# A change to a kernel

A Trainium2 kernel in raw Bass for eight cores. Each change is traced through the code before it is run; then its result is given, and at the end why.

## The inputs

From the reference program:

~~~python
kernel_name = 'mk_seq_preln_d1_jaxref_1024_51de8e'
def setup_inputs(seed: int = 0):
    np.random.seed(seed)
    _w = jnp.asarray
    def _L0_attn_setup():
        import jax, jax.numpy as jnp
        import numpy as np
        B, T, D = (1, 2048, 1024)
        H = 16
        HD = D // H
        WINDOW = 128
        NEG = -10000000000.0
        def _mask(t):
            i = jnp.arange(t)[:, None]
            j = jnp.arange(t)[None, :]
            return ((j <= i) & (j >= i - WINDOW)).astype(jnp.float32)
        def _genetic_fitness(g):
            t = g.shape[2]
            dot = jnp.einsum('bhid,bhjd->bhij', g, g)
            nrm = jnp.linalg.norm(g, axis=-1)
            corr = dot / (nrm[..., :, None] * nrm[..., None, :] + 1e-08)
            corr = jnp.nan_to_num(corr, nan=0.0, posinf=1.0, neginf=-1.0)
            m = _mask(t)[None, None]
            corr = corr * m
            corr = (corr + 1.0) / 2.0
            gene_means = jnp.mean(corr, axis=3)
            denom = gene_means + 0.5
            sum_inv = jnp.sum(1.0 / denom, axis=2, keepdims=True)
            gene_fitness = 1.0 / (denom * sum_inv)
            weighted = corr * gene_fitness[..., None]
            masked = weighted * m + (1.0 - m) * NEG
            return jax.nn.softmax(masked, axis=-1)
        key = jax.random.key(seed)
        ks = jax.random.split(key, 7)
        s = 1.0 / np.sqrt(D)
        return {'x': jax.random.normal(ks[0], (B, T, D), jnp.float32), 'Wg': jax.random.normal(ks[1], (D, D), jnp.float32) * s, 'bg': jax.random.normal(ks[2], (D,), jnp.float32) * 0.01, 'Wv': jax.random.normal(ks[3], (D, D), jnp.float32) * s, 'bv': jax.random.normal(ks[4], (D,), jnp.float32) * 0.01, 'Wo': jax.random.normal(ks[5], (D, D), jnp.float32) * s, 'bo': jax.random.normal(ks[6], (D,), jnp.float32) * 0.01}
    _L0_attn_in = _L0_attn_setup()
    def _L0_ffn_setup():
        import jax, jax.numpy as jnp
        import numpy as np
        import math
        BETA = 0.9
        THRESHOLD = 1.0
        NUM_STEPS = 5
        ALPHA = 2.0
        @jax.custom_vjp
        def spike_fn(u):
            return (u > 0).astype(u.dtype)
        def _spike_fwd(u):
            return (spike_fn(u), u)
        def _spike_bwd(u, g):
            s = jnp.pi / 2.0 * ALPHA * u
            return (g * (ALPHA / 2.0) / (1.0 + s * s),)
        spike_fn.defvjp(_spike_fwd, _spike_bwd)
        key = jax.random.key(seed)
        k1, k2, k3 = jax.random.split(key, 3)
        n_embd = 1024
        x = jax.random.normal(k1, (4, 2048, n_embd), dtype=jnp.float32)
        W_fc = jax.random.normal(k2, (4 * n_embd, n_embd), dtype=jnp.float32) / math.sqrt(n_embd)
        W_proj = jax.random.normal(k3, (n_embd, 4 * n_embd), dtype=jnp.float32) / math.sqrt(4 * n_embd)
        return {'x': x, 'W_fc': W_fc, 'W_proj': W_proj}
    _L0_ffn_in = _L0_ffn_setup()
    _d = {
        "L0_attn_x": _L0_attn_in["x"],
        "L0_attn_Wg": _L0_attn_in["Wg"],
        "L0_attn_bg": _L0_attn_in["bg"],
        "L0_attn_Wv": _L0_attn_in["Wv"],
        "L0_attn_bv": _L0_attn_in["bv"],
        "L0_attn_Wo": _L0_attn_in["Wo"],
        "L0_attn_bo": _L0_attn_in["bo"],
        "L0_ffn_W_fc": _L0_ffn_in["W_fc"],
        "L0_ffn_W_proj": _L0_ffn_in["W_proj"],
    }
    _x0 = _d["L0_attn_x"]
    _d["L0_attn_x"] = jax.random.normal(jax.random.fold_in(jax.random.key(seed), 1), (8, 2048, 1024), dtype=_x0.dtype)
    del _x0
    return _d
~~~

## The kernel

This version passes the check below. Parts that the changes do not touch are left out, as marked.

~~~python
import contextlib
import numpy as np
import ml_dtypes
import concourse.bass as bass
import concourse.mybir as mybir
F32 = mybir.dt.float32
BF16 = mybir.dt.bfloat16
AF = mybir.ActivationFunctionType
ALU = mybir.AluOpType
AX = mybir.AxisListType.X
T, D, H, HD, FF = 2048, 1024, 16, 64, 4096
NT = T // 128
NC = D // 128
NF = FF // 128
BLK = 12288
NX = 7
ND = 32
BETA, THRESHOLD, NUM_STEPS = 0.9, 1.0, 5
CONST_VALS = [0.0, 1.0, 1e-8, 1e-5]
def spike_count(y):
    one, beta = np.float32(THRESHOLD), np.float32(BETA)
    mem, n = np.float32(0.0), 0
    for _ in range(NUM_STEPS):
        reset = np.float32(1.0) if mem - one > 0 else np.float32(0.0)
        mem = np.float32(np.float32(np.float32(beta * mem) + y) - reset * one)
        n += 1 if mem - one > 0 else 0
    return n
def spike_thresholds():
    found = []
    for k in range(1, NUM_STEPS + 1):
        lo, hi = 0, int(np.float32(4.0).view(np.int32))
        while hi - lo > 1:
            mid = (lo + hi) // 2
            if spike_count(np.int32(mid).view(np.float32)) >= k:
                hi = mid
            else:
                lo = mid
        found.append(float(np.int32(lo).view(np.float32)))
    return found
def build_core():
    nc = bass.Bass("TRN2", target_bir_lowering=False)
    xin = nc.dram_tensor("xin", [T, D], F32, kind="ExternalInput")
    wgT = nc.dram_tensor("wgT", [D, D], F32, kind="ExternalInput")
    wvT = nc.dram_tensor("wvT", [D, D], F32, kind="ExternalInput")
    woT = nc.dram_tensor("woT", [D, D], F32, kind="ExternalInput")
    wfcT = nc.dram_tensor("wfcT", [D, FF], F32, kind="ExternalInput")
    wprojT = nc.dram_tensor("wprojT", [FF, D], F32, kind="ExternalInput")
    bgo = nc.dram_tensor("bgo", [2, D], F32, kind="ExternalInput")
    bvp = nc.dram_tensor("bvp", [128, NC], F32, kind="ExternalInput")
    identb = nc.dram_tensor("identb", [128, 128], BF16, kind="ExternalInput")
    onesf = nc.dram_tensor("onesf", [128, 128], F32, kind="ExternalInput")
    onesb = nc.dram_tensor("onesb", [128, 64], BF16, kind="ExternalInput")
    w64 = nc.dram_tensor("w64", [128, 128], BF16, kind="ExternalInput")
    band = nc.dram_tensor("band", [128, 1024], BF16, kind="ExternalInput")
    constsI = nc.dram_tensor("constsI", [128, 4], F32, kind="ExternalInput")
    out = nc.dram_tensor("out", [T, D], F32, kind="ExternalOutput")
    x2d = nc.dram_tensor("x2d", [T, D], F32)
    xtd = nc.dram_tensor("xtd", [NT, 128, D], BF16)
    es = contextlib.ExitStack()
    def sem(name):
        return es.enter_context(nc.semaphore("sem_" + name))
    KB = 1024
    base = (nc.sbuf_base + 63) // 64 * 64
    def at(name, off, n, dt):
        return nc.alloc_sbuf_tensor_at(name, [128, n], dt, offset=base + off)
# ... lines 66 to 115 left out
    w += 4 * KB
    xnT = [at(f"xnT{i if i < 2 else i + 2}", w + 2 * KB * i, 1024, BF16) for i in range(5)]
    xnT = xnT[:2] + xnTc + xnT[2:]
    w += 10 * KB
# ... lines 120 to 139 left out
    x2.append(x2c)
    x2r = [at(f"x2r{i}", w + 4 * KB * i, 1024, F32) for i in range(2)]
    w += 8 * KB
    rec = at("rec", w + 2 * KB, 512, F32)
    x2n = at("x2n", w + 4 * KB, 1024, BF16)
    xt2 = [at(f"xt2{i}", w + 6 * KB * i, 1024, BF16) for i in range(2)]
    ob = [at(f"ob{i}", w + 2 * KB * i, 512, F32) for i in range(3)]
    cnt = [at(f"cnt{i}", w + 6 * KB + KB * i, 512, BF16) for i in range(2)]
    w += 8 * KB
    xT2a = at("xT2a", w, 4096, BF16)
    xT2 = [xT2a, xT2b]
    esb = contextlib.ExitStack()
    psT = [esb.enter_context(nc.psum_tensor(f"psT{i}", [128, 1024], BF16)) for i in range(2)]
    esb.close()
    ps = es.enter_context(nc.psum_tensor("ps", [128, 4096], F32))
    def bank(k, n=1):
        return ps[:, 512 * k:512 * (k + n)]
    SB = [6, 2]
    FB = [6, 7, 2, 3]
    YB = [4, 0]
# ... lines 160 to 179 left out
    s_is, s_sm, s_scl, s_cm, s_cv = sem("is"), sem("sm"), sem("scl"), sem("cm"), sem("cv")
    s_S, s_e, s_m = sem("S"), sem("e"), sem("m")
# ... lines 182 to 189 left out
    s_xT2 = {b: sem(f"xT2{b}") for b in range(1, 4)}
    s_F, s_r, s_h = sem("F"), sem("r"), sem("h")
    s_pj, s_y, s_c, s_o = sem("pj"), sem("y"), sem("c"), sem("o")
    s_x2r = [sem("x2r0"), sem("x2r1")]
    s_out = [sem(f"out{i}") for i in range(3)]
    for i, v in enumerate(CONST_VALS):
        nc.const_aps.register(F32, v, con_sb[:, i:i + 1])
    CST = [(onesb_sb, onesb), (bvp_sb, bvp), (w64_sb, w64)]
    N_CST = 16 * (1 + len(CST))
    TH = spike_thresholds()
    def gT(t, c, r0, n=1):
        a = BLK * (t // 4) + 512 * c + 128 * (t % 4)
        return R1[r0:r0 + 64, a:a + 128 * n]
    def g2T(t, c, r0, n=1):
        a = BLK * (t // 4) + 4096 + 512 * c + 128 * (t % 4)
        return R1[r0:r0 + 64, a:a + 128 * n]
    def turned(t, second):
        a = BLK * (t // 4) + (4096 if second else 0)
        return R1[:, a:a + 4096].rearrange("p (c q) -> p c q", c=NC)[
            :, :, 128 * (t % 4):128 * (t % 4) + 128]
    def vtile(t):
        a = BLK * (t // 4) + 8192 + 1024 * (t % 4)
        return R1[:, a:a + 1024]
    def by_head(tensor, off, row):
        return bass.AP(tensor, off, [[row, 128], [1, H], [0, HD]])
    def heads(ap):
        return ap.rearrange("p (h d) -> p h d", h=H)
    def wfc(k, f):
        src, kk = (wfcA, k) if k < 4 else (wfcB, k - 4)
        return src[:, 4096 * kk + 128 * f:4096 * kk + 128 * f + 128]
    def wproj(f, nh):
        for src, f0, f1 in ((wpA, 0, 8), (wpB, 8, 20), (wpC, 20, 28), (wpD, 28, 32)):
            if f0 <= f < f1:
                return src[:, 1024 * (f - f0) + 512 * nh:1024 * (f - f0) + 512 * nh + 512]
    def hid(f):
        return hA[:, 512 * f:512 * f + 512] if f < 24 else hB[:, 512 * (f - 24):512 * (f - 23)]
    def scores(u):
        ap = bank(SB[u % 2], 2).rearrange("p (a k) -> p a k", a=2)
        return ap[:, :, 128:512] if u < 8 else ap
    def shares(tensor, u):
        ap = tensor[:].rearrange("p (a k) -> p a k", a=2)
        return ap[:, :, 128:512] if u < 8 else ap
    def x_tile(t):
        return xe[t - 2] if 2 <= t < 6 else xa[t % 2]
    def wait_x(engine, t):
        if 2 <= t < 6:
            engine.wait_ge(s_xe[t - 2], 16)
        else:
            engine.wait_ge(s_x[t % 2], 16 * (t // 2 + 1 if t < 2 else t // 2 - 1))
    def gene_bank(t, nh):
        return (1, 4)[nh] if t == 1 else 2 + nh
    def gene_count(t, nh):
        return {(0, 0): 1, (1, 0): 2, (0, 1): 3}.get((t, nh), 2 * t + nh + 1)
    V_ORDER = [(v, 0) for v in range(4)] + [(v, 1) for v in range(4)] + \
        [(v, nh) for v in range(4, NT - 3) for nh in range(2)]
    V_BEHIND = [0, 0, 0, 2, 3, 2, 1, 2, 2, 1, 2, 2, 1, 2, 2, 2]
    V_UNTIL = [sum(V_BEHIND[:t + 1]) for t in range(NT)]
    def values_at(t):
        return range(V_UNTIL[t] - V_BEHIND[t], V_UNTIL[t])
    def v_done(v):
        return V_ORDER.index((v, 1)) + 1
    def value_bank(i):
        return 4 + i % 2
    def wait_turned(engine, t, second):
        if second:
            engine.wait_ge(s_tg2[t % 2], 16 * (t // 2 + 1))
        else:
            engine.wait_ge(s_tg[t % 3], 16 * (t // 3 + 1))
    X2_AT = [tt % 3 for tt in range(12)] + [0, 1, 0, 1]
    def x2_stores(tt):
        return 16 * X2_AT[:tt + 1].count(X2_AT[tt])
    NB = 2 * (NT - 1) + 9 + 1
    def o_chunk(d):
        return d - 5 if 0 <= d - 5 < 2 * NT else None
    def x2_chunk(d):
        return d - 6 if 0 <= d - 6 < 2 * NT else None
    def at_step(d, first):
        return (d - first) // 2 if d >= first and (d - first) % 2 == 0 and \
            (d - first) // 2 < NT else None
    def early_f(d):
        return [2 * (d - ND), 2 * (d - ND) + 1] if d >= ND else []
    N_EARLY = 2 * (NB - ND)
    def sync_program(sp):
        sp.dma_start(out=xa[0][:], in_=xin[0:128, :]).then_inc(s_x[0], 16)
        sp.dma_start(out=con_sb[:], in_=constsI[:]).then_inc(s_con, 16)
        sp.dma_start(out=ident_sb[:], in_=identb[:]).then_inc(s_id, 16)
        sp.dma_start(out=bgB[0:1, :], in_=bgo[0:1, :]).then_inc(s_bg, 16)
        sp.dma_start(out=onesf_sb[:], in_=onesf[:]).then_inc(s_bg, 16)
        sp.dma_start(out=xa[1][:], in_=xin[128:256, :]).then_inc(s_x[1], 16)
        sp.wait_ge(s_wg[0], 16)
        sp.dma_start(out=xe[0][:], in_=xin[256:384, :]).then_inc(s_xe[0], 16)
        sp.dma_start(out=band_sb[:, 0:256], in_=band[:, 0:256]).then_inc(s_bd, 16)
        sp.wait_ge(s_wg[1], 16)
        sp.dma_start(out=xe[1][:], in_=xin[384:512, :]).then_inc(s_xe[1], 16)
        def load_x(t):
            sp.wait_ge(s_xn, t - 1)
            sp.dma_start(out=x_tile(t)[:], in_=xin[128 * t:128 * (t + 1), :]
                         ).then_inc(s_xe[t - 2] if t < 6 else s_x[t % 2], 16)
        load_x(4)
        for t in range(2, NT + 2):
            if t < 5:
                load_x(t + 3)
            elif 5 < t < NT - 2:
                load_x(t + 2)
            if t == 6:
                sp.dma_start(out=band_sb[:, 256:1024], in_=band[:, 256:1024]).then_inc(s_cst, 16)
                for dst, src in CST:
                    sp.dma_start(out=dst[:], in_=src[:]).then_inc(s_cst, 16)
            if t == 8:
                sp.dma_start(out=bo_sb[:], in_=bass.AP(bgo, D, [[0, 128], [1, D]])
                             ).then_inc(s_bo, 16)
            if 2 <= t <= NT + 1:
                q = t - 2
                sp.wait_ge(s_gh, q + 1)
                sp.dma_start_transpose(out=turned(q, False), in_=ghat[q % 3][:]
                                       ).then_inc(s_tg[q % 3], 16)
            if t >= 3:
                q = t - 3
                sp.wait_ge(s_g2, q + 1)
                sp.dma_start_transpose(out=turned(q, True), in_=gh2[q % 2][:]
                                       ).then_inc(s_tg2[q % 2], 16)
        sp.wait_ge(s_g2, NT)
        sp.dma_start_transpose(out=turned(NT - 1, True), in_=gh2[(NT - 1) % 2][:]
                               ).then_inc(s_tg2[(NT - 1) % 2], 16)
        def load_xr(tt):
            if tt >= 2:
                sp.wait_ge(s_x2, 2 * tt - 2)
            sp.dma_start(out=xr[tt % 2][:], in_=xin[128 * tt:128 * (tt + 1), :]
                         ).then_inc(s_xr[tt % 2], 16)
        def load_xT2(b):
            for i in range(2):
                sp.wait_ge(s_xst[i], 16 * 2 * b)
            if b >= 2:
                sp.wait_ge(s_F, NF * (b - 1))
            sp.dma_start(out=xT2[b % 2][:].rearrange("p (t k) -> p t k", t=4),
                         in_=xtd[4 * b:4 * b + 4, :, :].rearrange("t p k -> p t k")
                         ).then_inc(s_xT2[b], 16)
        def load_x2r(tt):
            if tt >= 2:
                sp.wait_ge(s_o, 2 * tt - 2)
            sp.wait_ge(s_x2st[X2_AT[tt]], x2_stores(tt))
            sp.dma_start(out=x2r[tt % 2][:], in_=x2d[128 * tt:128 * (tt + 1), :]
                         ).then_inc(s_x2r[tt % 2], 16)
        def store_xt(tt):
            sp.wait_ge(s_xt2, tt + 1)
            sp.dma_start(out=xtd[tt, :, :], in_=xt2[tt % 2][:]).then_inc(s_xst[tt % 2], 16)
        sp.wait_ge(s_V, 2 * NT - 4)
        sp.wait_ge(s_inv, NT)
        for t in range(NT - 3, NT):
            wait_turned(sp, t, False)
        for t in range(NT - 2, NT):
            wait_turned(sp, t, True)
        load_xr(0)
        load_xr(1)
        for tt in range(NT):
            sp.wait_ge(s_x2, 2 * tt + 2)
            if tt + 2 < NT:
                load_xr(tt + 2)
            sp.dma_start(out=x2d[128 * tt:128 * (tt + 1), :], in_=x2[X2_AT[tt]][:]
                         ).then_inc(s_x2st[X2_AT[tt]], 16)
            if tt - 1 >= 4:
                store_xt(tt - 1)
        store_xt(NT - 1)
        load_xT2(1)
        sp.wait_ge(s_x2n, NT)
        for tt in range(11, NT):
            sp.wait_ge(s_x2st[X2_AT[tt]], x2_stores(tt))
        load_x2r(0)
        load_x2r(1)
        for tt in range(NT):
            if tt % 4 == 0 and tt // 4 + 2 < 4:
                load_xT2(tt // 4 + 2)
            for nh in range(2):
                n = 2 * tt + nh
                sp.wait_ge(s_o, n + 1)
                sp.dma_start(out=out[128 * tt:128 * (tt + 1), 512 * nh:512 * nh + 512],
                             in_=ob[n % 3][:]).then_inc(s_out[n % 3], 16)
            if tt + 2 < NT:
                load_x2r(tt + 2)
        for i in range(3):
            sp.wait_ge(s_out[i], 16 * len(range(i, 2 * NT, 3)))
    def gpsimd_program(gp):
        def load_cols(dst, src, nh, s):
            gp.dma_start(out=dst[:].rearrange("p (c d) -> p c d", c=NC)[:, :, 512 * nh:512 * nh + 512],
                         in_=src[:].rearrange("(c p) d -> p c d", p=128)[:, :, 512 * nh:512 * nh + 512]
                         ).then_inc(s, 16)
        for nh in range(2):
            load_cols(wg_sb, wgT, nh, s_wg[nh])
        gp.wait_ge(s_wg[1], 16)
        load_cols(wv_sb, wvT, 0, s_wv[0])
        gp.wait_ge(s_bd, 16)
        wait_x(gp, 3)
        wait_x(gp, 4)
        load_cols(wv_sb, wvT, 1, s_wv[1])
        def load_wfc(k):
            dst = wfcA[:, 4096 * k:4096 * (k + 1)] if k < 4 else wfcB[:, 4096 * (k - 4):4096 * (k - 3)]
            gp.dma_start(out=dst, in_=wfcT[128 * k:128 * (k + 1), :]).then_inc(s_wfc, 16)
        for t in range(NT):
            if t == NT - 1:
                gp.wait_ge(s_G, 2 * NT)
                load_wfc(0)
                load_wfc(1)
            if 5 <= t < 13:
                c = t - 5
                gp.dma_start(out=wo_sb[:, 1024 * c:1024 * c + 1024],
                             in_=woT[128 * c:128 * c + 128, :]).then_inc(s_wo, 16)
            gp.wait_ge(s_inv, t + 1)
            gp.wait_ge(s_gh, min(t + 2, NT))
            if t >= 2:
                wait_turned(gp, t - 2, True)
            gp.tensor_tensor(heads(gh2[t % 2][:]), heads(ghat[t % 3][:]),
                             by_head(inv_sb, H * t, 256), ALU.mult).then_inc(s_g2, 1)
        gp.wait_ge(s_PV, 4)
        gp.wait_ge(s_Vh, 4)
        load_wfc(2)
        gp.wait_ge(s_PV, 8)
        load_wfc(3)
        gp.wait_ge(s_PV, 12)
        load_wfc(4)
        gp.wait_ge(s_PV, 15)
        load_wfc(5)
        gp.wait_ge(s_PV, 18)
        load_wfc(6)
        gp.wait_ge(s_PV, 21)
        load_wfc(7)
        def load_wproj(dst, f0, f1, s):
            gp.dma_start(out=dst[:].rearrange("p (j d) -> p j d", d=1024),
                         in_=wprojT[128 * f0:128 * f1, :].rearrange("(j p) d -> p j d", p=128)
                         ).then_inc(s, 16)
        gp.wait_ge(s_PV, 28)
        load_wproj(wpA, 0, 8, s_wp[0])
        load_wproj(wpB, 8, 20, s_wp[1])
        gp.wait_ge(s_O, 2 * NT)
        load_wproj(wpC, 20, 28, s_wp[2])
        load_wproj(wpD, 28, 32, s_wp[3])
    def tensor_program(te):
        def turn(dst, src):
            for c in range(NC):
                mm = te.transpose(dst[:, 128 * c:128 * c + 128], src[:, 128 * c:128 * c + 128],
                                  ident_sb[:])
            return mm
        def turn_x(t):
            te.wait_ge(s_xn, t + 1)
            if t > 0:
                te.wait_ge(s_xT, t)
            turn(psT[0], xn[t % 2]).then_inc(s_trx, 1)
        def value_half(v, nh, at_bank):
            for k in range(NC):
                mm = te.matmul(bank(at_bank), xnT[v % NX][:, 128 * k:128 * k + 128],
                               wv_sb[:, 1024 * k + 512 * nh:1024 * k + 512 * nh + 512],
                               start=(k == 0), stop=(k == NC - 1))
            return mm
        def values(i):
            v, nh = V_ORDER[i]
            if v == 0:
                te.wait_ge(s_wv[nh], 16)
            if i == 0:
                te.wait_ge(s_g, 4)
            if i >= 2:
                te.wait_ge(s_vev, i - 1)
            value_half(v, nh, value_bank(i)).then_inc(s_V, 1)
        def last_values(v, nh):
            if v == NT - 3 and nh == 0:
                te.wait_ge(s_cv, 2)
            elif v == NT - 2:
                te.wait_ge(s_vev, 2 * NT - 5 + nh)
            elif v == NT - 1:
                te.wait_ge(s_vh, nh + 1)
            value_half(v, nh, nh).then_inc(s_Vh if v >= NT - 2 else s_V, 1)
        def genes(t, nh):
            if nh == 0:
# ... lines 461 to 469 left out
            for k in range(NC):
                mm = te.matmul(bank(gene_bank(t, nh)), xnT[t % NX][:, 128 * k:128 * k + 128],
                               wg_sb[:, 1024 * k + 512 * nh:1024 * k + 512 * nh + 512],
                               start=(k == 0), stop=(k == NC - 1))
            mm.then_inc(s_G, 1)
        def window(q):
            te.wait_ge(s_gh, q + 1)
            if q == 0:
                te.wait_ge(s_bs, 1)
            for nh in range(2):
                if q > 0:
                    te.wait_ge(s_pw, 2 * q - 1 + nh)
                    te.matmul(bank(6 + nh), bandm[:, 0:128],
                              ghat[(q - 1) % 3][:, 512 * nh:512 * nh + 512],
                              start=True, stop=False)
                te.matmul(bank(6 + nh), bandm[:, 128:256],
                          ghat[q % 3][:, 512 * nh:512 * nh + 512],
                          start=(q == 0), stop=True).then_inc(s_W, 1)
# ... lines 488 to 490 left out
        for nh in range(2):
            mm = te.matmul(bank(4 + nh), onesf_sb[0:1, :], bgB[0:1, 512 * nh:512 * nh + 512],
                           start=True, stop=True)
        mm.then_inc(s_bm, 1)
        def constant_row(nh):
            if nh == 0:
                te.wait_ge(s_xT, NT)
                te.wait_ge(s_bvr, 1)
                te.wait_ge(s_wo, 16 * NC)
            for c in range(NC):
                mm = te.matmul(bank(nh), bvrep[:, 128 * c:128 * c + 128],
                               wo_sb[:, 1024 * c + 512 * nh:1024 * c + 512 * nh + 512],
                               start=(c == 0), stop=(c == NC - 1))
            mm.then_inc(s_cm, 1)
        genes(0, 0)
        turn_x(1)
# ... lines 507 to 551 left out
        def score(u):
# ... lines 553 to 566 left out
            if qa > 0:
                for a in range(2):
                    te.matmul(bank(b0 + a)[:, 0:128], gT(qa - 1, p, 64 * a), g2T(qa, p, 64 * a),
                              start=True, stop=True)
            for a in range(2):
                te.matmul(bank(b0 + a)[:, 128:384], gT(qa, p, 64 * a), g2T(qa, p, 64 * a, 2),
                          start=True, stop=True)
            for a in range(2):
                mm = te.matmul(bank(b0 + a)[:, 384:512], gT(qa + 1, p, 64 * a),
                               g2T(qa + 1, p, 64 * a), start=True, stop=True)
            mm.then_inc(s_S, 1)
        def weigh(d, what, dst, s):
            for k in range(2):
# ... lines 580 to 583 left out
                def lhs(t, a):
                    if what == "ones":
                        return onesb_sb[:]
                    return vtile(t)[:, 128 * p + 64 * a:128 * p + 64 * a + 64]
# ... lines 588 to 593 left out
                        te.matmul(dst[64 * a:64 * a + 64, c0:c0 + 128], lhs(qa - 1, a),
                                  e[:, 512 * a:512 * a + 128], start=False, stop=False,
                                  tile_position=(0, 64 * a))
                for a in range(2):
                    mm = te.matmul(dst[64 * a:64 * a + 64, c0 + 128:c0 + 256], lhs(qa + 1, a),
                                   e[:, 512 * a + 384:512 * a + 512], start=False, stop=True,
                                   tile_position=(0, 64 * a))
            mm.then_inc(s, 1)
        def first_matrix(F):
            b, f = F // NF, F % NF
            if F == 0:
                te.wait_ge(s_wfc, 16 * NC)
            if f == 0:
                if b == 0:
                    te.wait_ge(s_xt2, 4)
                else:
                    te.wait_ge(s_xT2[b], 16)
            if F >= 4:
                te.wait_ge(s_r, F - 3)
            elif F == 0:
                te.wait_ge(s_e, 2 * ND)
            for k in range(NC):
                if b == 0:
                    rhs = xT2a[:, 512 * k:512 * k + 512]
                else:
                    rhs = xT2[b % 2][:].rearrange("p (t k q) -> p t k q", t=4, k=NC)[:, :, k, :]
                mm = te.matmul(bank(FB[F % 4]), wfc(k, f), rhs, start=(k == 0),
                               stop=(k == NC - 1))
            mm.then_inc(s_F, 1)
        def second_matrix(b):
            for tti in range(4):
                tt = 4 * b + tti
                y0 = YB[tt % 2]
                if tt == 0:
                    te.wait_ge(s_pv, ND)
                    te.wait_ge(s_ln, ND)
                if tt == 1:
                    te.wait_ge(s_x2, 2 * NT)
                    te.wait_ge(s_xt2, NT)
                if tt >= 2:
                    te.wait_ge(s_y, 2 * tt - 2)
                order = [(f, nh) for f in range(NF) for nh in range(2)]
                if tt == NT - 1:
                    order = [(f, nh) for nh in range(2) for f in range(NF)]
                for f, nh in order:
                    if tti == 0 and nh == 0:
                        te.wait_ge(s_h, NF * b + f + 1)
                    if tt == 0 and nh == 0 and f in (0, 8, 20, 28):
                        te.wait_ge(s_wp[(0, 8, 20, 28).index(f)], 16)
                    mm = te.matmul(bank(y0 + nh), hid(f)[:, 128 * tti:128 * tti + 128],
                                   wproj(f, nh), start=(f == 0), stop=(f == NF - 1))
                    if f == NF - 1:
                        mm.then_inc(s_pj, 1)
        score(0)
        score(1)
        last_values(NT - 3, 1)
        for d in range(NB):
            oc = o_chunk(d)
            if oc is not None:
                tt, nh = oc // 2, oc % 2
                g = tt // 2
                te.wait_ge(s_pv, 4 * (g + 1))
                if tt > 0:
                    te.wait_ge(s_x2, 2 * tt - 1 + nh)
                else:
                    te.wait_ge(s_ch, 2)
                    te.wait_ge(s_vh, 3 + nh)
                if nh == 1 and tt >= 2:
                    te.wait_ge(s_xt2, tt - 1)
                te.matmul(bank(nh), w64_sb[:], cvh[:, 512 * nh:512 * nh + 512], start=True,
                          stop=False)
                for c in range(NC):
                    mm = te.matmul(bank(nh),
                                   pvT[g % 2][:, 256 * c + 128 * (tt % 2):256 * c + 128 * (tt % 2) + 128],
                                   wo_sb[:, 1024 * c + 512 * nh:1024 * c + 512 * nh + 512],
                                   start=False, stop=(c == NC - 1))
                mm.then_inc(s_O, 1)
            if d < ND and 2 * d + 2 < 2 * ND:
                score(2 * d + 2)
            tt = at_step(d, 9)
            if tt is not None:
                te.wait_ge(s_x2n, tt + 1)
                te.wait_ge(s_x2, min(2 * NT, 2 * tt + 4))
                turn(psT[1], x2n).then_inc(s_t2, 1)
            if d < ND:
                if 2 * d + 3 < 2 * ND:
# ... lines 680 to 683 left out
                if d > 0:
                    te.wait_ge(s_ln, d)
                else:
                    te.wait_ge(s_vev, 2 * NT - 6)
                if d == 1:
                    te.wait_ge(s_vev, 2 * NT - 4)
                weigh(d, "ones", bank(5), s_den)
                if d > 0:
                    te.wait_ge(s_pv, d)
                weigh(d, "v", bank(4), s_PV)
            for f in early_f(d):
                first_matrix(f)
        for b in range(4):
            for f in range(NF):
                if b > 0 or f >= N_EARLY:
                    first_matrix(NF * b + f)
            second_matrix(b)
    def vector_program(ve):
        def stats(t):
            src = x_tile(t)
            wait_x(ve, t)
            if t >= 2:
                ve.wait_ge(s_mv, t - 1)
            for i in range(2):
                ve.bn_stats(st6[t % 2][:, 6 * i:6 * i + 6], src[:, 512 * i:512 * i + 512]
                            ).then_inc(s_bn, 1)
            ve.wait_ge(s_bn, 2 * t + 2)
            ve.bn_aggr(mv[:, 2 * (t % 4):2 * (t % 4) + 2], st6[t % 2][:]).then_inc(s_mv, 1)
        def shift(t):
            m = mv[:, 2 * (t % 4):2 * (t % 4) + 1]
            ve.wait_ge(s_rs, t + 1)
            ve.scalar_tensor_tensor(m, m, -1.0, rstd[:, t % 4:t % 4 + 1], ALU.mult, ALU.mult
                                    ).then_inc(s_nm, 1)
        stats(0)
# ... lines 718 to 720 left out
        def added(t, nh):
            ve.wait_ge(s_G, gene_count(t, nh))
            if t >= 2:
                ve.wait_ge(s_sq, t - 1)
                ve.wait_ge(s_gh, t - 1)
            ve.tensor_tensor(g_sb[t % 2][:, 512 * nh:512 * nh + 512], bank(gene_bank(t, nh)),
                             bgB[:, 512 * nh:512 * nh + 512], ALU.add).then_inc(s_g, 1)
        def lengths(t):
            ve.wait_ge(s_sq, t + 1)
            ve.tensor_reduce(ssq[:, 16 * (t % 2):16 * (t % 2) + 16], heads(gsq[:]), AX, ALU.add
                             ).then_inc(s_ssq, 1)
        def unit_genes(t):
            ve.wait_ge(s_rq, t + 1)
            if t >= 3:
                ve.wait_ge(s_W, 2 * (t - 1))
                ve.wait_ge(s_g2, t - 2)
                wait_turned(ve, t - 3, False)
            ve.tensor_tensor(heads(ghat[t % 3][:]), heads(g_sb[t % 2][:]),
                             by_head(rq, 16 * (t % 2), 32), ALU.mult).then_inc(s_gh, 1)
        def products(q):
            for nh in range(2):
                ve.wait_ge(s_W, 2 * q + nh + 1)
                ve.wait_ge(s_ge, q)
                ve.tensor_tensor(prod[:, 512 * nh:512 * nh + 512], bank(6 + nh),
                                 ghat[q % 3][:, 512 * nh:512 * nh + 512], ALU.mult
                                 ).then_inc(s_pw, 1)
        def summed(q):
            ve.wait_ge(s_pw, 2 * q + 2)
            if q >= 2:
                ve.wait_ge(s_inv, q - 1)
            ve.tensor_reduce(gene[:, 16 * (q % 2):16 * (q % 2) + 16], heads(prod[:]), AX, ALU.add
                             ).then_inc(s_ge, 1)
        ve.wait_ge(s_bb, 1)
# ... lines 754 to 762 left out
        ve.wait_ge(s_bd, 16)
        ve.tensor_scalar(bandm[:], band_sb[:, 0:256], 1.0 / (2 * T), None, ALU.mult
                         ).then_inc(s_bs, 1)
        unit_genes(0)
# ... lines 767 to 811 left out
        for nh in range(2):
            ve.wait_ge(s_cm, nh + 1)
            if nh == 0:
                ve.wait_ge(s_V, v_done(NT - 5))
            ve.tensor_tensor(cvec[:, 512 * nh:512 * nh + 512], bank(nh),
                             bo_sb[:, 512 * nh:512 * nh + 512], ALU.add).then_inc(s_cv, 1)
        ve.wait_ge(s_is, 1)
        ve.tensor_reduce(isum[:], ps[:, 512 * 6:512 * 6 + 256].rearrange("p (t h) -> p h t", h=H),
                         AX, ALU.add).then_inc(s_sm, 1)
        ve.wait_ge(s_sm, 1)
        ve.reciprocal(irec[:], isum[:]).then_inc(s_sm, 1)
        ve.wait_ge(s_sm, 2)
        for a in range(2):
            ve.tensor_scalar(scale2[64 * a:64 * a + 64, :],
                             irec[64 * a:64 * a + 64, :].rearrange("p (c a) -> p a c", a=2)[:, a, :],
                             0.5, None, ALU.mult).then_inc(s_sm, 1)
        ve.wait_ge(s_sm, 4)
        def scaled(u):
            g, p = u // 8, u % 8
            if g % 2 == 0 and u < 2 * ND:
                if p == 0:
                    for t in range(2 * g, 2 * g + 4):
                        wait_turned(ve, t, False)
                a = BLK * (g // 2) + 512 * p
                ve.tensor_scalar(R1[:, a:a + 512], R1[:, a:a + 512], scale2[:, p:p + 1], None,
                                 ALU.mult).then_inc(s_scl, 1)
        for u in range(4):
            scaled(u)
        def masked(u):
            ve.wait_ge(s_e, u + 1)
            e = shares(e_sb[u % 4], u)
            ve.tensor_tensor(e, e, shares(band_sb, u), ALU.mult).then_inc(s_m, 1)
        def squared(F):
            b, f = F // NF, F % NF
            ve.wait_ge(s_r, F + 1)
            if f == 0 and b > 0:
                ve.wait_ge(s_pj, 8 * b)
            ve.tensor_tensor(hid(f), frb[F % 3][:], frb[F % 3][:], ALU.mult).then_inc(s_h, 1)
        for d in range(NB):
            if d < ND:
# ... lines 852 to 855 left out
            oc = x2_chunk(d)
            if oc is not None:
                tt, nh = oc // 2, oc % 2
                ve.wait_ge(s_O, oc + 1)
                ve.wait_ge(s_xr[tt % 2], 16 * (tt // 2 + 1))
                if tt >= 3:
                    ve.wait_ge(s_x2st[X2_AT[tt]], x2_stores(tt) - 16)
                ve.tensor_tensor(x2[X2_AT[tt]][:, 512 * nh:512 * nh + 512], bank(nh),
                                 xr[tt % 2][:, 512 * nh:512 * nh + 512], ALU.add).then_inc(s_x2, 1)
            for f in early_f(d - 1):
                squared(f)
            if 0 < d <= ND:
# ... lines 868 to 870 left out
                    ve.wait_ge(s_V, 2 * NT - 4)
                elif q == 4:
                    ve.wait_ge(s_Vh, 4)
                ve.wait_ge(s_rec, q + 1)
                ve.wait_ge(s_PV, q + 1)
                if g >= 2 and q % 4 == 0:
                    ve.wait_ge(s_O, 4 * (g - 1))
                ve.tensor_tensor(pvT[g % 2][:, 512 * (q % 4):512 * (q % 4) + 512], bank(4), rec[:],
                                 ALU.mult).then_inc(s_pv, 1)
            if 1 <= d <= 4:
                n = d - 1
                ve.wait_ge(s_Vh, n + 1)
                ve.wait_ge(s_cv, 2)
                ve.tensor_copy(vtile(NT - 2 + n // 2)[:, 512 * (n % 2):512 * (n % 2) + 512],
                               bank(n % 2)).then_inc(s_vh, 1)
            if d == 2:
                ve.tensor_copy(cvh[:], cvec[:]).then_inc(s_ch, 1)
            if d == 3:
                ve.wait_ge(s_ch, 1)
                ve.tensor_tensor(cvh[64:128, :], cvec[64:128, :], cvh[64:128, :], ALU.subtract
                                 ).then_inc(s_ch, 1)
            tt = at_step(d, 7)
            if tt is not None:
                ve.wait_ge(s_x2, 2 * tt + 2)
                if tt >= 2:
                    ve.wait_ge(s_mv2, tt - 1)
                else:
                    ve.wait_ge(s_mv, NT)
                for i in range(2):
                    ve.bn_stats(st6[tt % 2][:, 6 * i:6 * i + 6], x2[X2_AT[tt]][:, 512 * i:512 * i + 512]
                                ).then_inc(s_bn2, 1)
                ve.wait_ge(s_bn2, 2 * tt + 2)
                ve.bn_aggr(mv[:, 2 * (tt % 4):2 * (tt % 4) + 2], st6[tt % 2][:]).then_inc(s_mv2, 1)
            tt = at_step(d, 8)
            if tt is not None:
                ve.wait_ge(s_rs2, tt + 1)
                if tt > 0:
                    ve.wait_ge(s_t2, tt)
                ve.tensor_scalar(x2n[:], x2[X2_AT[tt]][:], mv[:, 2 * (tt % 4):2 * (tt % 4) + 1],
                                 rstd[:, tt % 4:tt % 4 + 1], ALU.subtract, ALU.mult
                                 ).then_inc(s_x2n, 1)
        def spikes(tt, nh):
            n = 2 * tt + nh
            y = bank(YB[tt % 2] + nh)
            ve.wait_ge(s_pj, n + 1)
            ve.tensor_scalar(cnt[n % 2][:], y, TH[0], None, ALU.is_gt).then_inc(s_c, 1)
            for k in range(1, NUM_STEPS):
                ve.wait_ge(s_c, 4 * n + k)
                if k == 1 and n > 0:
                    ve.wait_ge(s_o, n)
                op = ve.scalar_tensor_tensor(cnt[(n + k) % 2][:], y, TH[k], cnt[(n + k - 1) % 2][:],
                                             ALU.is_gt, ALU.add)
                op.then_inc(s_c if k < NUM_STEPS - 1 else s_y, 1)
            ve.wait_ge(s_y, n + 1)
            ve.wait_ge(s_x2r[tt % 2], 16 * (tt // 2 + 1))
            if n >= 3:
                ve.wait_ge(s_out[n % 3], 16 * (n // 3))
            ve.scalar_tensor_tensor(ob[n % 3][:], cnt[(n + NUM_STEPS - 1) % 2][:], 1.0 / NUM_STEPS,
                                    x2r[tt % 2][:, 512 * nh:512 * nh + 512], ALU.mult, ALU.add
                                    ).then_inc(s_o, 1)
        for f in early_f(NB - 1):
            squared(f)
        for b in range(4):
            for f in range(NF):
                if b > 0 or f >= N_EARLY:
                    squared(NF * b + f)
            if b == 0:
                for i in range(2):
                    ve.wait_ge(s_xst[i], 16 * 6)
                ve.wait_ge(s_t2, NT)
            for tti in range(4):
                for nh in range(2):
                    spikes(4 * b + tti, nh)
    def scalar_program(sc):
        sc.wait_ge(s_con, 16)
        def rstd_of(t, s_in, s_mid, s_done):
            sc.wait_ge(s_in, t + 1)
            sc.activation(lnv[:, t % 4:t % 4 + 1], mv[:, 2 * (t % 4) + 1:2 * (t % 4) + 2], AF.Ln,
                          bias=1e-5).then_inc(s_mid, 1)
            sc.wait_ge(s_mid, t + 1)
            sc.activation(rstd[:, t % 4:t % 4 + 1], lnv[:, t % 4:t % 4 + 1], AF.Exp, scale=-0.5
                          ).then_inc(s_done, 1)
        def out_x(t):
            sc.wait_ge(s_trx, t + 1)
            if t >= NX:
                sc.wait_ge(s_V, v_done(t - NX))
            sc.activation(xnT[t % NX][:], psT[0][:], AF.Identity).then_inc(s_xT, 1)
        def out_v(i):
            v, nh = V_ORDER[i]
            sc.wait_ge(s_V, i + 1)
            sc.activation(vtile(v)[:, 512 * nh:512 * nh + 512], bank(value_bank(i)),
                          AF.Identity).then_inc(s_vev, 1)
        def normed(t):
            sc.wait_ge(s_nm, t + 1)
            if t >= 2:
                sc.wait_ge(s_trx, t - 1)
            sc.activation(xn[t % 2][:], x_tile(t)[:], AF.Identity,
                          bias=mv[:, 2 * (t % 4):2 * (t % 4) + 1], scale=rstd[:, t % 4:t % 4 + 1]
                          ).then_inc(s_xn, 1)
        rstd_of(0, s_mv, s_lv, s_rs)
        normed(0)
        out_x(0)
        sc.wait_ge(s_bm, 1)
        sc.activation(bgB[:], bank(4, 2), AF.Identity).then_inc(s_bb, 1)
        rstd_of(1, s_mv, s_lv, s_rs)
        normed(1)
        def unit(t):
            sc.wait_ge(s_ssq, t + 1)
            sc.activation(lnq[:], ssq[:, 16 * (t % 2):16 * (t % 2) + 16], AF.Ln, bias=1e-8
                          ).then_inc(s_lq, 1)
            sc.wait_ge(s_lq, t + 1)
            sc.activation(rq[:, 16 * (t % 2):16 * (t % 2) + 16], lnq[:], AF.Exp, scale=-0.5
                          ).then_inc(s_rq, 1)
        def inverse(q):
            ln = lni[:, 16 * (q % 2):16 * (q % 2) + 16]
            sc.wait_ge(s_ge, q + 1)
            sc.activation(ln, gene[:, 16 * (q % 2):16 * (q % 2) + 16], AF.Ln, bias=1.0
                          ).then_inc(s_li, 1)
            sc.wait_ge(s_li, q + 1)
            sc.activation(inv_sb[:, H * q:H * (q + 1)], ln, AF.Exp, scale=-1.0
                          ).then_inc(s_inv, 1)
        def squares(t):
            sc.wait_ge(s_g, 4 if t == 1 else 2 * t + 2 if t else 3)
            if t > 0:
                sc.wait_ge(s_ssq, t)
            sc.activation(gsq[:], g_sb[t % 2][:], AF.Square).then_inc(s_sq, 1)
# ... lines 997 to 1045 left out
        def last_v(nh):
            sc.wait_ge(s_V, 2 * (NT - 3) + nh + 1)
            sc.activation(vtile(NT - 3)[:, 512 * nh:512 * nh + 512], bank(nh), AF.Identity
                          ).then_inc(s_vev, 1)
        def exps(u):
            sc.wait_ge(s_S, u + 1)
            if u == 0:
                sc.wait_ge(s_xn, NT)
            if u >= 4:
                sc.wait_ge(s_PV, u // 2 - 1)
            sc.activation(shares(e_sb[u % 4], u), scores(u), AF.Exp).then_inc(s_e, 1)
        def relu(F):
            sc.wait_ge(s_F, F + 1)
            if F == 0:
                sc.wait_ge(s_x2st[2], x2_stores(11))
            if F >= 3:
                sc.wait_ge(s_h, F - 2)
            sc.activation(frb[F % 3][:], bank(FB[F % 4]), AF.Relu).then_inc(s_r, 1)
        def out_t(tt):
            sc.wait_ge(s_t2, tt + 1)
            if tt < 4:
                dst = xT2a[:].rearrange("p (c q) -> p c q", c=NC)[:, :, 128 * tt:128 * tt + 128]
                sc.activation(dst, psT[1][:].rearrange("p (c q) -> p c q", c=NC), AF.Identity
                              ).then_inc(s_xt2, 1)
            else:
                if tt >= 6:
                    sc.wait_ge(s_xst[tt % 2], 16 * ((tt - 4) // 2))
                sc.activation(xt2[tt % 2][:], psT[1][:], AF.Identity).then_inc(s_xt2, 1)
        for d in range(NB):
            if d < ND:
                exps(2 * d)
                if at_step(d, 10) is not None:
                    out_t(at_step(d, 10))
                exps(2 * d + 1)
# ... lines 1080 to 1082 left out
            if 0 < d <= ND:
                q = d - 1
                sc.wait_ge(s_den, q + 1)
                if q > 0:
                    sc.wait_ge(s_pv, q)
                else:
                    sc.wait_ge(s_inv, NT)
                    for t in range(NT - 3, NT):
                        wait_turned(sc, t, False)
                    sc.wait_ge(s_g2, NT)
                sc.activation(rec[:], bank(5), AF.Ln).then_inc(s_ln, 1)
                sc.wait_ge(s_ln, q + 1)
                sc.activation(rec[:], rec[:], AF.Exp, scale=-1.0).then_inc(s_rec, 1)
            tt = at_step(d, 8)
            if tt is not None:
                rstd_of(tt, s_mv2, s_lv2, s_rs2)
            if d >= ND - 1 and at_step(d, 9) is not None:
                out_t(at_step(d, 9))
            for f in early_f(d):
                relu(f)
        for F in range(N_EARLY, 4 * NF):
            relu(F)
    block = es.enter_context(nc.Block())
# ... lines 1106 to 1111 left out
def prep_inputs(xb, Wg, bg, Wv, bv, Wo, bo, W_fc, W_proj):
    bf = ml_dtypes.bfloat16
    f32 = np.float32
    j = np.arange(128)[:, None]
    i = np.arange(128)[None, :]
    band = np.concatenate([i <= j, i >= j], axis=1).astype(f32)
    return {
# ... lines 1119 to 1130 left out
        "band": np.tile(band, (1, 4)).astype(bf),
        "constsI": np.tile(np.array([CONST_VALS], dtype=f32), (128, 1)),
# ... lines 1133 to 1151 left out
~~~

## The check

Each version is built for the chip and then run in the instruction-level simulator with its race detector on. The run must end, and the outputs must be finite and agree with the reference within bounds. A version can fail by a data race, a semaphore race, a deadlock, NaN or inf, wrong values, a read of memory that it has not written, or a refusal by the build. The simulator fills memory that was never written with NaN and refuses most reads of bytes that still belong to an earlier tile. The race detector takes semaphore waits and drains, with what follows from them, as order. Queue order serves between TensorE's matmuls and transposes, except in the row-tile case below; on another engine it does not order a compute instruction's write after an earlier compute instruction's read, whatever the distance. It also counts as data races, when nothing orders them, two engines on one PSUM bank and 32-partition quadrant, reads included; two matmuls from different row tiles of one tiling mode into one bank and quadrant; and two Pool instructions in which different Q7 cores both read or both write the same 16 partitions, the cores being counted from each operand's start partition. A wait on an engine's compute instruction covers its earlier compute instructions. Most reads of SBUF or PSUM bytes last written under another tensor's name are refused, padding included.

## Change 1, to the kernel above

~~~diff
--- before.py
+++ after.py
@@ -269,6 +269,11 @@
     def early_f(d):
         return [2 * (d - ND), 2 * (d - ND) + 1] if d >= ND else []
     N_EARLY = 2 * (NB - ND)
+    N_PART = 2 * NT + 1
+    def part(n):
+        if n < 2 * NT - 1:
+            return n // 2, n % 2, 0, 512
+        return NT - 1, 1, 256 * (n - 2 * NT + 1), 256 * (n - 2 * NT + 2)
     def sync_program(sp):
         sp.dma_start(out=xa[0][:], in_=xin[0:128, :]).then_inc(s_x[0], 16)
         sp.dma_start(out=con_sb[:], in_=constsI[:]).then_inc(s_con, 16)
@@ -359,15 +364,15 @@
         for tt in range(NT):
             if tt % 4 == 0 and tt // 4 + 2 < 4:
                 load_xT2(tt // 4 + 2)
-            for nh in range(2):
-                n = 2 * tt + nh
+            for n in range(2 * tt, 2 * tt + 2 if tt < NT - 1 else N_PART):
+                nh, q0, q1 = part(n)[1:]
                 sp.wait_ge(s_o, n + 1)
-                sp.dma_start(out=out[128 * tt:128 * (tt + 1), 512 * nh:512 * nh + 512],
-                             in_=ob[n % 3][:]).then_inc(s_out[n % 3], 16)
+                sp.dma_start(out=out[128 * tt:128 * (tt + 1), 512 * nh + q0:512 * nh + q1],
+                             in_=ob[n % 3][:, q0:q1]).then_inc(s_out[n % 3], 16)
             if tt + 2 < NT:
                 load_x2r(tt + 2)
         for i in range(3):
-            sp.wait_ge(s_out[i], 16 * len(range(i, 2 * NT, 3)))
+            sp.wait_ge(s_out[i], 16 * len(range(i, N_PART, 3)))
     def gpsimd_program(gp):
         def load_cols(dst, src, nh, s):
             gp.dma_start(out=dst[:].rearrange("p (c d) -> p c d", c=NC)[:, :, 512 * nh:512 * nh + 512],
@@ -632,10 +637,17 @@
                     te.wait_ge(s_xt2, NT)
                 if tt >= 2:
                     te.wait_ge(s_y, 2 * tt - 2)
-                order = [(f, nh) for f in range(NF) for nh in range(2)]
-                if tt == NT - 1:
-                    order = [(f, nh) for nh in range(2) for f in range(NF)]
-                for f, nh in order:
+                if tt >= NT - 2:
+                    for n in range(2 * tt, 2 * tt + 2 if tt == NT - 2 else N_PART):
+                        nh, q0, q1 = part(n)[1:]
+                        for f in range(NF):
+                            mm = te.matmul(bank(y0 + nh)[:, q0:q1],
+                                           hid(f)[:, 128 * tti:128 * tti + 128],
+                                           wproj(f, nh)[:, q0:q1], start=(f == 0),
+                                           stop=(f == NF - 1))
+                        mm.then_inc(s_pj, 1)
+                    continue
+                for f, nh in [(f, nh) for f in range(NF) for nh in range(2)]:
                     if tti == 0 and nh == 0:
                         te.wait_ge(s_h, NF * b + f + 1)
                     if tt == 0 and nh == 0 and f in (0, 8, 20, 28):
@@ -909,24 +921,25 @@
                 ve.tensor_scalar(x2n[:], x2[X2_AT[tt]][:], mv[:, 2 * (tt % 4):2 * (tt % 4) + 1],
                                  rstd[:, tt % 4:tt % 4 + 1], ALU.subtract, ALU.mult
                                  ).then_inc(s_x2n, 1)
-        def spikes(tt, nh):
-            n = 2 * tt + nh
-            y = bank(YB[tt % 2] + nh)
+        def spikes(n):
+            tt, nh, q0, q1 = part(n)
+            y = bank(YB[tt % 2] + nh)[:, q0:q1]
             ve.wait_ge(s_pj, n + 1)
-            ve.tensor_scalar(cnt[n % 2][:], y, TH[0], None, ALU.is_gt).then_inc(s_c, 1)
+            ve.tensor_scalar(cnt[n % 2][:, q0:q1], y, TH[0], None, ALU.is_gt).then_inc(s_c, 1)
             for k in range(1, NUM_STEPS):
                 ve.wait_ge(s_c, 4 * n + k)
                 if k == 1 and n > 0:
                     ve.wait_ge(s_o, n)
-                op = ve.scalar_tensor_tensor(cnt[(n + k) % 2][:], y, TH[k], cnt[(n + k - 1) % 2][:],
-                                             ALU.is_gt, ALU.add)
+                op = ve.scalar_tensor_tensor(cnt[(n + k) % 2][:, q0:q1], y, TH[k],
+                                             cnt[(n + k - 1) % 2][:, q0:q1], ALU.is_gt, ALU.add)
                 op.then_inc(s_c if k < NUM_STEPS - 1 else s_y, 1)
             ve.wait_ge(s_y, n + 1)
             ve.wait_ge(s_x2r[tt % 2], 16 * (tt // 2 + 1))
             if n >= 3:
                 ve.wait_ge(s_out[n % 3], 16 * (n // 3))
-            ve.scalar_tensor_tensor(ob[n % 3][:], cnt[(n + NUM_STEPS - 1) % 2][:], 1.0 / NUM_STEPS,
-                                    x2r[tt % 2][:, 512 * nh:512 * nh + 512], ALU.mult, ALU.add
+            ve.scalar_tensor_tensor(ob[n % 3][:, q0:q1], cnt[(n + NUM_STEPS - 1) % 2][:, q0:q1],
+                                    1.0 / NUM_STEPS,
+                                    x2r[tt % 2][:, 512 * nh + q0:512 * nh + q1], ALU.mult, ALU.add
                                     ).then_inc(s_o, 1)
         for f in early_f(NB - 1):
             squared(f)
@@ -938,9 +951,8 @@
                 for i in range(2):
                     ve.wait_ge(s_xst[i], 16 * 6)
                 ve.wait_ge(s_t2, NT)
-            for tti in range(4):
-                for nh in range(2):
-                    spikes(4 * b + tti, nh)
+            for n in range(8 * b, 8 * b + 8 if b < 3 else N_PART):
+                spikes(n)
     def scalar_program(sc):
         sc.wait_ge(s_con, 16)
         def rstd_of(t, s_in, s_mid, s_done):
~~~

### Trace

1. The hunks, in order.
- Hunk 1 adds `N_PART = 33` and `part(n)`. For n = 0..30 it returns `(n // 2, n % 2, 0, 512)`. For n = 31 it returns (15, 1, 0, 256), and for n = 32 it returns (15, 1, 256, 512).
- Hunk 2, `sync_program`: the stores to `out` run over parts, from `ob[n % 3][:, q0:q1]`, waiting on `s_o` and raising `s_out[n % 3]`. The final waits count `range(i, N_PART, 3)`.
- Hunk 3, `second_matrix`: tiles 14 and 15 get one accumulation group of 32 matmuls per part into `bank(y0 + nh)[:, q0:q1]`, each raising `s_pj` once. Tiles 0..13 keep the f-major order.
- Hunk 4, `spikes(n)`: `y`, `cnt`, `ob` and `x2r` are sliced by `q0:q1`. It touches `s_pj`, `s_c`, `s_y`, `s_o`, `s_x2r`, `s_out`.
- Hunk 5: the Vector loop runs n over `8 * b .. 8 * b + 7`, and 24..32 for b = 3.

2. Banks per part. `YB = [4, 0]` and `y0 = YB[tt % 2]`.
- Tile 14: y0 = 4, so part 28 goes to bank 4 and part 29 to bank 5.
- Tile 15: y0 = 0. Part 30 goes to bank 0, columns 0:512. Part 31 goes to bank 1, columns 0:256. Part 32 goes to bank 1, columns 256:512.
- `bank(k)` is `ps[:, 512 * k:512 * (k + 1)]`, 512 fp32 values, one 2 KiB bank. Parts 31 and 32 therefore share bank 1 on all 128 partitions.

3. Semaphore counts: can every wait be met?
- `s_pj`: tiles 0..13 give two increments each, 28 in all. Tile 14 gives 29 and 30. Tile 15 gives 31, 32 and 33. `spikes(n)` waits `s_pj >= n + 1`, at most 33.
- `squared` waits `s_pj >= 8 * b` for b = 1..3, at most 24, in the unchanged range.
- `s_c`: each `spikes` call adds 1 for the `tensor_scalar` and 1 for each of k = 1, 2, 3, so four. The wait `4 * n + k` for n = 32, k = 4 is 132, which is 128 from parts 0..31 plus 4.
- `s_y` and `s_o` gain one per part and reach 33. The sync queue waits `s_o >= n + 1`, at most 33.
- `s_out`: `range(0, 33, 3)`, `range(1, 33, 3)` and `range(2, 33, 3)` each hold 11 values, so each final wait is 176. Parts with n % 3 = 2 are 2, 5, ..., 32, eleven stores.
- `load_x2r(15)` waits `s_o >= 28`, and parts 30..32 wait `s_x2r[1] >= 128`, eight loads of odd tiles.
No wait asks for more than is raised, and TensorE's last wait, `s_y >= 28`, depends only on parts up to 27, so no cycle forms.

4. Waits skipped by `continue`. The skipped loop holds `te.wait_ge(s_h, ...)` under `tti == 0` and `te.wait_ge(s_wp[...], 16)` under `tt == 0`. Tiles 14 and 15 have tti = 2 and 3, so neither wait applied. The `s_h` waits up to 128 were met at tile 12, earlier on the TensorE queue, and cover the reads of `hid(f)`. `te.wait_ge(s_y, 2 * tt - 2)` stands above the new block and is kept.

5. Bank reuse across tiles. Tile 14 waits `s_y >= 26`: parts 24 and 25, tile 12, have finished reading banks 4 and 5. Tile 15 waits `s_y >= 28`: parts 26 and 27, tile 13, have finished reading banks 0 and 1. While part 29 is written into bank 5, Vector may read bank 4 for part 28; while part 31 is written into bank 1, it may read bank 0 for part 30. Those pairs are on different banks.

6. Is Vector's read of part 31 ordered against the matmuls of part 32?
- TensorE issues part 31's 32 matmuls, with `mm.then_inc(s_pj, 1)` taking `s_pj` to 32. The loop `for n in range(2 * tt, ... N_PART)` goes straight on to part 32. It holds no `wait_ge`.
- `spikes(31)` waits `s_pj >= 32`, then `ve.tensor_scalar(cnt[1][:, 0:256], y, ...)` reads bank 1, columns 0:256, followed by four more reads for k = 1..4.
- Part 32's matmuls write bank 1, columns 256:512. To follow the reads they would need `s_y >= 32`; TensorE's last wait is `s_y >= 28`. To precede the reads, Vector would need `s_pj >= 33`; it waits for 32.
- Vector's other waits in `spikes(31)` do not supply the order: `s_c`, `s_o >= 31` and `s_y >= 32` come from Vector itself, and `s_x2r[1]` and `s_out[1] >= 160` stand after the reads and lead back only to earlier parts.
The columns are disjoint, but the Trainium skill, "PSUM — Partial Sum Buffer", states that two engines on one bank and 32-partition quadrant collide even on disjoint columns, and that PSUM is to be guarded by bank and quadrant, not by address. The check counts the same pair as a data race. A TensorE write and a VectorE read meet on bank 1, in all four quadrants, with no wait between them.

7. Accumulation flags in bank 1. Part 32's first matmul has `start=True` and clears the written-bits of the whole bank. The same skill page states that only bits are cleared, the data stays, and matmuls complete in program order. Part 31's group has ended by then, so its sums in columns 0:256 are intact and the values alone would be right.

8. SBUF slices.
- `cnt`: part 31 writes `cnt[1][:, 0:256]` first, then alternates, each read covering columns just written under an `s_c` wait, the final one under `s_y >= 32`. Its first write follows part 30's read of `cnt[1]` at k = 4, closed by `ve.wait_ge(s_y, 31)`. Its k = 1 write to `cnt[0]` waits `s_o >= 31`, after part 30's final read of `cnt[0]`.
- Part 32 starts in `cnt[0][:, 256:512]`, last read by part 30, which part 31's `s_o >= 31` wait covers. Its final read is `cnt[36 % 2] = cnt[0]`, written at k = 4.
- `ob`: part 31 writes `ob[1][:, 0:256]` after `s_out[1] >= 160`, ten stores (n = 1..28). Part 32 writes `ob[2][:, 256:512]` after `s_out[2] >= 160` (n = 2..29). Each store reads the slice just written.
- `out` rows 1920:2048 get columns 0:512, 512:768 and 768:1024, so coverage is complete.

9. Operand legality. The new matmuls have 256 fp32 output columns inside one bank, a 128-column stationary operand and a 256-column slice of `wproj(f, nh)`. The Vector instructions take one PSUM input. No memory is added. The left-out parts (genes, kernel, prep_inputs, score, weigh) hold none of the deciding lines.

10. Weighing. Counts, operands, SBUF slices and values close in steps 3 to 5 and 7 to 9. Step 6 does not close: `spikes(31)` reads bank 1 while part 32 writes it, and no semaphore orders the two on any schedule. The forecast is a data race, a PSUM bank conflict between TensorE and VectorE on bank 1 at the last tile.

Verdict before the run: it fails with a data race (chance of passing: 3 in 100).

### Result

The version failed with a data race.

~~~text
PsumBankConflict: PSUM bank conflict (core 0): DVE READ(ps) and the earlier PE WRITE(ps) both use PSUM bank 1, partitions 0-31, and nothing orders them: the earlier instruction is PE instruction #4317 and engine DVE is only synchronized with PE instructions through #4289.
Prior Instruction I-5664 :  PE Matmult out=[dt.float32@ps_set+768:[[4096, 128], [1, 256]]] in=[dt.bfloat16@wpC_76_set+7936:[[8192, 128], [1, 256]], dt.bfloat16@hB_112_set+1920:[[4096, 128], [1, 128]]] start_tensor_calc=False stop_tensor_calc=False tile_size=(128, 128) tile_position=(0, 0) 
Current Instruction I-7465 : DVE TensorScalarPtr out=[dt.bfloat16@cnt1_131_set:[[512, 128], [1, 256]]] in=[dt.float32@ps_set+512:[[4096, 128], [1, 256]], 0.24419429898262024] op0=AluOpType.is_gt reverse0=False op1=AluOpType.bypass reverse1=False apply_transpose=False is_tensor_scalar_addr=False is_scalar_tensor_tensor=False is_tensor_tensor_scan=False negate_second_output=False  update:S[sem_c]++1
~~~

## Trying a fix

Step 6 found this fault. PE #4289 ends part 31; #4317 is part 32 at f = 27, writing `ps` column 768, while DVE reads part 31 from column 512. Part 32 needs its own bank: bank 2, idle since `relu(126)`, needs no wait that would serialize the parts.

~~~diff
--- before.py
+++ after.py
@@ -275,4 +275,6 @@
             return n // 2, n % 2, 0, 512
         return NT - 1, 1, 256 * (n - 2 * NT + 1), 256 * (n - 2 * NT + 2)
+    def part_bank(n):
+        return FB[2] if n == N_PART - 1 else YB[(n // 2) % 2] + n % 2
     def sync_program(sp):
         sp.dma_start(out=xa[0][:], in_=xin[0:128, :]).then_inc(s_x[0], 16)
@@ -642,5 +644,5 @@
                         nh, q0, q1 = part(n)[1:]
                         for f in range(NF):
-                            mm = te.matmul(bank(y0 + nh)[:, q0:q1],
+                            mm = te.matmul(bank(part_bank(n))[:, q0:q1],
                                            hid(f)[:, 128 * tti:128 * tti + 128],
                                            wproj(f, nh)[:, q0:q1], start=(f == 0),
@@ -924,5 +926,5 @@
         def spikes(n):
             tt, nh, q0, q1 = part(n)
-            y = bank(YB[tt % 2] + nh)[:, q0:q1]
+            y = bank(part_bank(n))[:, q0:q1]
             ve.wait_ge(s_pj, n + 1)
             ve.tensor_scalar(cnt[n % 2][:, q0:q1], y, TH[0], None, ALU.is_gt).then_inc(s_c, 1)
~~~

Parts 31 and 32 now use banks 1 and 2. Bank 2's last Scalar read, `relu(126)`, precedes the `s_h >= 128` that TensorE met at tile 12, through `s_r`; Vector waited on `s_r` too. Its earlier matmuls precede part 32 in TensorE's queue. Banks of parts 0 to 31 and all counts stay unchanged. The remaining risk is a second fault in the `cnt` or `ob` slices, which step 8 closes. Chance of passing: 95 in 100.

The patched version passed the check.

The pass confirms that bank 2 cures the reported conflict and that no second fault lay behind it in this run. The patched version was not run on a chip. No wait is added, so the split and the overlap of part 32's matmuls with `spikes(31)` remain. The price is one more bank at the last tile. The run supports the order through `s_h` and `s_r` that the forecast names. A bank of its own is not the only cure: a wait for `s_y >= 32` before part 32 would also order the pair, but it would give up that overlap.

## Why change 1 failed

The deciding rule is in the Trainium skill, "PSUM — Partial Sum Buffer": two engines collide per bank and quadrant, even on disjoint columns. In the kernel before change 1 each `s_pj` increment came from the last matmul into a whole bank, so nothing more was written there until `s_y` allowed it.

A chip can be harmed too: that page reports a collision error and mostly wrong reads when such accesses overlap (not run on a chip).

The trace in hindsight. Step 6 decided it, on the banks of step 2. The message reports partitions 0-31, one of the four quadrants that step 6 names.

The counts of steps 3, 5 and 8 recompute (33, 132, 176, 128, 26, 28, 160). The patched version keeps those waits and slices, and its pass supports them in the simulator. Step 7's claim that part 31's sums survive `start=True` is not tested by that pass, since the patched version puts the two groups in different banks. Step 6 rested on no left-out line. The list of left-out parts in step 9 is incomplete: lines of the Vector and Scalar programs are left out too.

To carry over. When one PSUM bank is split by columns into parts that each raise their own semaphore count, check whether TensorE writes the next part while another engine reads the finished one. Disjoint columns do not separate two engines on one bank and quadrant, two readers included; another bank or quadrant, or a wait, does.
